# A change to a kernel

A Trainium2 kernel in raw Bass. Each change is traced through the code before it is run; then its result is given, and at the end why.

## The inputs

From the reference program:

~~~python
kernel_name = 'mk_adaln_d1_jaxref_r4_a2eb44'
~~~

The reference program's inputs, by name, type and shape:

~~~text
L0_attn_x: float32 [8, 1024, 256]
L0_attn_wq: float32 [256, 256]
L0_attn_aq: float32 [16, 256]
L0_attn_bq: float32 [256, 16]
L0_attn_wk: float32 [256, 256]
L0_attn_ak: float32 [16, 256]
L0_attn_bk: float32 [256, 16]
L0_attn_wv: float32 [256, 256]
L0_attn_av: float32 [16, 256]
L0_attn_bv: float32 [256, 16]
L0_attn_wo: float32 [256, 256]
L0_attn_ao: float32 [16, 256]
L0_attn_bo: float32 [256, 16]
L0_ffn_Wg: float32 [4, 256]
L0_ffn_bg: float32 [4]
L0_ffn_Wi: float32 [1024, 256]
L0_ffn_Wo: float32 [256, 1024]
L0_ffn_A: float32 [4, 4, 256]
L0_ffn_B: float32 [4, 1024, 4]
L0_c: float32 [8, 256]
L0_wmod: float32 [256, 1536]
~~~

## The kernel

This version passes the check below. Parts that the changes do not touch are left out, as marked.

~~~python
from contextlib import ExitStack
import concourse.bass as bass
from concourse import mybir
F32 = mybir.dt.float32
BF16 = mybir.dt.bfloat16
I32 = mybir.dt.int32
ALU = mybir.AluOpType
ACT = mybir.ActivationFunctionType
AX = mybir.AxisListType
P = 128
DH = 16
HG = 4
SPLIT = 6
Q_PARTS = (0, 0, 1, 1, 0, 2)
K_PARTS = (0, 1, 0, 1, 2, 0)
KS = SPLIT * DH
BIG = -3.0e38
LN_EPS = 1e-5
RSQRT_SEED = float(0x5F3759DF)
GATE_MIN = 0.25
DENSE = frozenset("su t1 pj vp ct op t2 rt rx mt rb fa wa ce nm".split())
GOES_ON = {"fa": "fb", "wa": "w"}
def attention_units():
    return [(c, kt) for c in range(2) for kt in range(4 * (c + 1))]
UNITS = attention_units()
NU = len(UNITS)
GROUPS = 4
MAX_BANKS = 3
SCORE_BANKS = 2
NM_UNIT = NU - 3
HALF_READ = (7, NU - 1)
VG_UNIT = 8
V_FREE = (GROUPS - 2) * NU + VG_UNIT + 1
V_NEEDED = (GROUPS - 1) * NU + VG_UNIT
def max_steps():
    steps = []
    for qt in range(8):
        if qt >= 4:
            steps += [(h, 1, qt, 0) for h in range(HG)]
        heads = {0: [4], 1: [2, 2] if qt < 4 else [2, 1, 1]}.get(qt % 4, [1] * HG)
        steps += [(sum(heads[:i]), n, qt, qt // 4) for i, n in enumerate(heads)]
    assert len(steps) % MAX_BANKS == 0
    return steps
def unit_queries(c, kt):
    q0 = max(kt * P, c * 512)
    return q0, (c + 1) * 512 - q0
def score_steps(slot, c, kt):
    n = unit_queries(c, kt)[1]
    heads = {128: 4, 256: 2}.get(n, 1)
    return [("qk", slot, c, kt, h, heads) for h in range(0, HG, heads)]
def max_keys(qt, chunk):
    return min((qt + 1) * P - chunk * 512, 512)
def pe_cost(step):
    if step[0] == "mx":
        _, _, _, heads, qt, chunk = step
        return (max_keys(qt, chunk) + P * (qt // 4 == chunk)) * heads / 2.4
    return {"ct": 300, "op": 1750, "t1": 300, "t2": 300, "rt": 1000, "rx": 200, "mt": 500, "rb": 300,
            "pj": 1750, "vp": 1750, "fa": 1950, "fb": 250, "wa": 1750, "w": 1750, "ce": 450, "nm": 850}.get(step[0], 0)
def body_plan(pre, post, lead):
    queue = []
    def put(unit, *steps):
        queue.extend((unit, (s,)) for s in steps)
    early = [("pj", w, ot, half) for ot in range(2) for half in range(2) for w in "qk"]
    early.insert(4, ("ps", 0))
    late = [("vp", i) for i in range(4)]
    if post:
        put(1, ("ce", GROUPS - 1, 1))
    if pre:
# ... lines 69 to 88 left out
        for half in range(2):
# ... lines 90 to 100 left out
    total = GROUPS * (sum(unit_cost) + sum(pe_cost(("mx", 0, *s)) for s in max_steps())) + fixed
# ... lines 102 to 116 left out
        first = sum(row_maxima[:k])
        mx = [("mx", (g + 1) % 2, *s) for s in max_steps()[first:first + row_maxima[k]]] if more else []
# ... lines 119 to 154 left out
def relus_covered(steps):
    steps = list(steps)
    for i in range(len(steps) - 1):
        if steps[i][0] == steps[i + 1][0] == "fb":
            near = [j for j in range(i + 2, len(steps)) if steps[j][0] in ("mx", "qk")]
            if near:
                steps.insert(i + 1, steps.pop(near[0]))
    return steps
def hidden_quads(half):
    return [(("fa", half, ft), ("fa", half, ft + 1), ("fb", half, ft), ("fb", half, ft + 1))
            for ft in range(0, 8, 2)]
# ... lines 166 to 173 left out
    mx = [("mx", 0, *s) for s in max_steps()]
# ... lines 175 to 179 left out
def epilogue_plan():
    plan = [("xl",), ("ce", GROUPS - 1, 1)] + [("ct", i) for i in range(4)] + [("op", i) for i in range(4)]
    plan += [("ls2",), ("ln2",)] + [("t2", i) for i in range(4)] + [("rt",), ("rx",), ("ro",)]
    plan += [("mt", v) for v in range(2)] + [("rb", half) for half in range(2)]
    for half in range(2):
        for quad in hidden_quads(half):
            plan += quad
        plan += [s for t in range(4) for s in (("wa", half, t), ("w", half, t))]
    return plan
N_PROJECTION_SETUP = 9
N_SETUP = 19
def tallied(step, bank):
# ... lines 192 to 208 left out
    return names
def with_banks(plan, first):
    n, steps, open_at = first, [], {}
    for s in plan:
# ... lines 213 to 222 left out
def walk(eng, batches, run, late=None):
# ... lines 224 to 229 left out
            def done(name, now=dict(counts)):
                return now.get(name, 0)
# ... lines 232 to 246 left out
    phase(epilogue_plan(), batches)
def after(eng, sem, value):
    if value > 0:
        eng.wait_ge(sem, value)
def adaln_block(nc, x, wq, aq, bq, wk, ak, bk, wv, av, bv, wo, ao, bo, Wg, bg, Wi, Wo, A, Bm, c, wmod, out):
    NB, S, D = x.shape
    R = aq.shape[0]
    F = Wi.shape[0]
    E, RK, _ = A.shape
    T = S // P
    KC = D // P
    FT = F // P
    HB = S // 2
    LORA_SCALE = 1.0 / R
    SCORE_SCALE = float(DH) ** -0.5
    assert (S, D, R, F, E * RK, NB) == (1024, 256, DH, 1024, DH, 8)
    x_t = x.rearrange("b (t p) d -> b p t d", p=P)
    out_t = out.rearrange("b (t p) d -> b t p d", p=P)
    with ExitStack() as ctx:
        def sb(name, shape, dt=F32):
            return ctx.enter_context(nc.sbuf_tensor(name, shape, dt))
        def sem(name):
            return ctx.enter_context(nc.semaphore(name))
        ident = sb("ident", [P, P])
        ident_b = sb("ident_b", [P, P], BF16)
        causal_b = sb("causal_b", [P, P], BF16)
        w_t = sb("w_t", [P, 4, KC, D])
        wi_t = sb("wi_t", [P, KC, F])
        wo_t = sb("wo_t", [P, FT, D])
        rout_t = sb("rout_t", [P, KC, 32])
        b_stack = sb("b_stack", [P, F], BF16)
        bg_b = sb("bg_b", [P, E])
        prio = sb("prio", [P, T, E])
        mod_t = sb("mod_t", [P, NB, 8])
        mod1 = sb("mod1", [P, 4])
        mod2 = sb("mod2", [P, 4])
        gates_b = sb("gates_b", [P, 2 * D])
        xin = sb("xin", [P, T, D])
# ... lines 285 to 293 left out
        q_st = sb("q_st", [P, 2, HG, S], BF16)
        k_st = sb("k_st", [P, 2, HG, S], BF16)
# ... lines 296 to 328 left out
        bt_pad = qp_f[:, 2048:2048 + 4 * D].rearrange("p (m d) -> p m d", m=4)
# ... lines 330 to 343 left out
        st = ctx.enter_context(nc.psum_tensor("st", [P, SCORE_BANKS, HB], F32))
        ov = ctx.enter_context(nc.psum_tensor("ov", [P, HB], F32))
        mxs = ctx.enter_context(nc.psum_tensor("mxs", [P, MAX_BANKS, HB], F32))
        dense = ctx.enter_context(nc.psum_tensor("dense", [P, 2, HB], F32))
        def dense_bank(bank):
            db = dense[:, bank or 0, :]
            return db, db.bitcast(BF16)
        of_group = [s[2:5] for u in UNITS for s in score_steps(0, *u)]
        assert len(of_group) % SCORE_BANKS == 0
        def score_bank(ch, kt, h0):
            return of_group.index((ch, kt, h0)) % SCORE_BANKS
        def evacuated(eng, done):
            for i in range(2):
                after(eng, dense_free[i], done(f"bank{i}"))
        q_d, k_d = (nc.dram_tensor(f"{w}_parts_scratch", [2, P, 3, S], BF16, kind="Internal").ap() for w in "qk")
        gates_d = nc.dram_tensor("gates_scratch", [NB, 2 * D], F32, kind="Internal").ap()
        projections_in = sem("projections_in")
        ffn_in = sem("ffn_in")
        cond_in = sem("cond_in")
        wmod_in = sem("wmod_in")
        expert_in = sem("expert_in")
        zeroed = sem("zeroed")
        consts_ready = sem("consts_ready")
        ones_ready = sem("ones_ready")
        gates_out = sem("gates_out")
        setup_chain = sem("setup_chain")
        cond_exp = sem("cond_exp")
        xin_in = sem("xin_in")
        x1_in = sem("x1_in")
        gates_in = sem("gates_in")
        norm1_ready = sem("norm1_ready")
        norm2_ready = sem("norm2_ready")
        norm_chain = sem("norm_chain")
        dense_full = sem("dense_full")
        dense_free = [sem(f"dense_free{i}") for i in range(2)]
        base_full = sem("base_full")
        relu_done = sem("relu_done")
        part1_ready = sem("part1_ready")
        rest_ready = sem("rest_ready")
        part2_ready = sem("part2_ready")
        part3_ready = sem("part3_ready")
        stack_in = [[sem(f"stack_in{s}{half}") for half in range(2)] for s in range(2)]
        parts_out = [sem(f"parts_out{i}") for i in range(2)]
        max_full = sem("max_full")
        max_free = sem("max_free")
        negm_split = sem("negm_split")
        negm_ready = sem("negm_ready")
        negm_hi = sem("negm_hi")
        m_row_in = sem("m_row_in")
        scores_ready = sem("scores_ready")
        exp_done = sem("exp_done")
        fenced = sem("fenced")
        masked = sem("masked")
        vg_ready = sem("vg_ready")
# ... lines 398 to 409 left out
        WNAMES = "qkvo"
        NORM_LINKS = 2 * T + 1 + 2 + 3 * 3
        ROUTE_LINKS = 23
        block = ctx.enter_context(nc.Block())
        @block.sync
        def _(sp):
            sp.dma_start(c_raw[0:NB, :], c).then_inc(cond_in, 16)
            sp.dma_start(wmod_sb, wmod.rearrange("(k p) n -> p k n", p=P)).then_inc(wmod_in, 16)
            sp.dma_start(xin[:, :, :], x_t[0]).then_inc(xin_in, 16)
            sp.wait_ge(zeroed, 2)
            for m, (w, a, b) in enumerate(((wq, aq, bq), (wk, ak, bk), (wv, av, bv), (wo, ao, bo))):
                sp.dma_start(w_raw[:, m], w.rearrange("(t p) d -> p t d", p=P)).then_inc(projections_in, 16)
                sp.dma_start(a_pad[0:R, m], a).then_inc(projections_in, 16)
                sp.dma_start(b_raw[:, m], b.rearrange("(t p) r -> p t r", p=P)).then_inc(projections_in, 16)
            sp.dma_start(r_raw[0:E, :], Wg).then_inc(ffn_in, 16)
            sp.dma_start(r_raw[E:E + DH, :], A.rearrange("e r d -> (e r) d")).then_inc(expert_in, 16)
            sp.dma_start(wi_raw, Wi.rearrange("(t p) d -> p t d", p=P)).then_inc(ffn_in, 16)
            sp.dma_start(wo_raw, Wo.rearrange("(t p) f -> p t f", p=P)).then_inc(ffn_in, 16)
            for e in range(E):
                sp.dma_start(eb_raw[:, :, e * RK:(e + 1) * RK],
                             Bm[e].rearrange("(t p) r -> p t r", p=P)).then_inc(expert_in, 16)
            sp.dma_start(bg_b[:, :], bg.partition_broadcast(P)).then_inc(ffn_in, 16)
            def run(step, done, it, bank):
                kind, *a = step
                db, db_b = dense_bank(bank)
                if kind == "xin":
                    after(sp, dense_full, done("full"))
                    sp.dma_start(xin[:, :, :], x_t[(it + 2) % NB]).then_inc(xin_in, 16)
                elif kind == "xl":
                    sp.wait_ge(out_ready, done("w") + 1)
                    sp.dma_start(x1[:, :, :], x_t[it - 1]).then_inc(x1_in, 16)
                    sp.wait_ge(gates_out, 16)
                    sp.dma_start(gates_b[:, :], gates_d[it - 1].partition_broadcast(P)).then_inc(gates_in, 16)
                elif kind == "ps":
                    ot = a[0]
                    sp.wait_ge(part3_ready, done("pj"))
                    for s in range(2):
                        for half in range(2):
                            after(sp, stack_in[s][half], done(f"rs{s}{half}") * (2 * SPLIT * 16))
                    for dst, src in ((q_d, q_part), (k_d, k_part)):
                        sp.dma_start(dst[ot], src[:, ot, :, :]).then_inc(parts_out[ot], 16)
                elif kind == "rs":
                    slot, half, g = a
                    ot, lower = divmod(g, 2)
                    after(sp, scores_ready, done("qk"))
                    sp.wait_ge(parts_out[ot], done(f"ps{ot}") * (2 * 16))
                    rows = slice(lower * HG * DH, (lower + 1) * HG * DH)
                    cols = slice(half * HB, (half + 1) * HB)
                    for s in range(SPLIT):
                        for dst, src, part in ((q_st, q_d, Q_PARTS[s]), (k_st, k_d, K_PARTS[s])):
                            heads = src[ot, rows, part, cols].rearrange("(j d) n -> d j n", j=HG)
                            sp.dma_start(dst[s * DH:(s + 1) * DH, slot, :, cols],
                                         heads).then_inc(stack_in[slot][half], 16)
                elif kind == "nm":
                    sp.wait_ge(dense_free[bank], done(f"bank{bank}") + 1)
                    for j in range(HG):
                        sp.dma_start(q_st[KS:KS + 2, a[0], j, :], m_row[2 * j:2 * j + 2, :]).then_inc(m_row_in, 16)
                elif kind == "w":
                    half, t = a
                    sp.wait_ge(out_ready, done("w") + 2)
                    sp.dma_start(out_t[it - 1, 4 * half + t], ob[:, t % 2, :]).then_inc(out_done[t % 2], 16)
            walk(sp, NB, run)
            for s in out_done:
                sp.wait_ge(s, 16 * (NB * T // 2 + 1))
        @block.gpsimd
        def _(pool):
            nc.gpsimd.memset(fence[:, 0:3], 0.0).then_inc(consts_ready, 1)
            nc.gpsimd.memset(a_pad, 0.0).then_inc(zeroed, 1)
            nc.gpsimd.memset(r_raw[0:32, :], 0.0).then_inc(zeroed, 1)
            nc.gpsimd.memset(bt_pad, 0.0).then_inc(zeroed, 1)
            nc.gpsimd.memset(ident[:, :], 0.0).then_inc(zeroed, 1)
            nc.gpsimd.memset(causal_b[:, :], 0.0).then_inc(zeroed, 1)
            pool.wait_ge(zeroed, 5)
            nc.gpsimd.affine_select(out=ident[:, :], in_=ident[:, :], compare_op=ALU.not_equal, fill=1.0,
                                    base=0, pattern=[[-1, P]], channel_multiplier=1).then_inc(zeroed, 1)
            pool.wait_ge(zeroed, 6)
            nc.gpsimd.tensor_copy(ident_b[:, :], ident[:, :]).then_inc(consts_ready, 1)
            nc.gpsimd.affine_select(out=causal_b[:, :], in_=causal_b[:, :], compare_op=ALU.is_ge, fill=BIG,
                                    base=0, pattern=[[-1, P]], channel_multiplier=1).then_inc(consts_ready, 1)
            nc.gpsimd.memset(v_g[:, :, :, :, :], 0.0).then_inc(zeroed, 1)
            pool.wait_ge(zeroed, 7)
            nc.gpsimd.memset(v_g[:, :, :, :, DH:DH + 1], 1.0).then_inc(consts_ready, 1)
            for e in range(E):
                nc.gpsimd.memset(prio[:, :, e:e + 1], float(E - e)).then_inc(consts_ready, 1)
            pool.wait_ge(consts_ready, 8)
            nc.gpsimd.memset(k_st[KS:KS + 2, :, :, :], 1.0).then_inc(ones_ready, 1)
            pool.wait_ge(ones_ready, 1)
            for i in range(2):
                nc.gpsimd.memset(ob[:, i, :], 0.0).then_inc(out_done[i], 16)
            nc.gpsimd.memset(fence[:, 0:1], 0.0).then_inc(out_ready, 1)
            def run(step, done, it, bank):
                kind, *a = step
                if kind == "qk":
                    slot, ch, kt, h0, heads = a
                    if kt // 4 == ch and h0 + heads == HG:
                        par = UNITS.index((ch, kt)) % 2
                        pool.wait_ge(exp_done, done("qk") + 1)
                        after(pool, fenced, done("qk diagonal"))
                        nc.gpsimd.tensor_tensor(fence[:, 0:1], fence[:, 1:2], fence[:, 2:3],
                                                ALU.mult).then_inc(fenced, 1)
                        tri = probs[:, par, :, 0:P]
                        nc.gpsimd.affine_select(
                            out=tri, in_=tri, compare_op=ALU.is_ge, fill=0.0, base=0,
                            pattern=[[0, HG], [1, P]], channel_multiplier=-1).then_inc(masked, 1)
                elif kind == "pj":
                    which, ot, half = a
                    dst = (q_part if which == "q" else k_part)[:, ot, :, half * HB:(half + 1) * HB]
                    par = 0 if which == "q" else 1
                    pool.wait_ge(part2_ready, done("pj") + 1)
                    nc.gpsimd.tensor_tensor(dst[:, 2, :], rest[:, par, :], dst[:, 1, :],
                                            ALU.subtract).then_inc(part3_ready, 1)
                elif kind == "fb":
                    half, ft = a
                    pool.wait_ge(dense_free[bank], done(f"bank{bank}"))
                    nc.gpsimd.tensor_tensor(hid[:, ft, :], hid[:, ft, :], second[:, ft % 2, :],
                                            ALU.add).then_inc(hid_ready, 1)
                elif kind == "w":
                    half, t = a
                    pool.wait_ge(dense_free[bank], done(f"bank{bank}"))
                    nc.gpsimd.tensor_tensor(ob[:, t % 2, :], ob[:, t % 2, :], x1[:, 4 * half + t, :],
                                            ALU.add).then_inc(out_ready, 1)
            walk(pool, NB, run)
        @block.tensor
        def _(pe):
            def setup(i, db, db_b):
                if i == 0:
                    pe.wait_ge(consts_ready, 8)
                    pe.wait_ge(setup_chain, 3)
                    for k in range(KC):
                        last = nc.tensor.transpose(db[:, k * NB:(k + 1) * NB], c_sil[0:NB, k * P:(k + 1) * P],
                                                   ident[0:NB, 0:NB])
                elif i == 1:
                    pe.wait_ge(wmod_in, 16)
                    for n, piece in enumerate((0, 1, 2, 3, 6, 7, 8, 9)):
                        for k in range(KC):
                            last = nc.tensor.matmul(db[:, n * NB:(n + 1) * NB],
                                                    wmod_sb[:, k, piece * P:(piece + 1) * P], cond_t[:, k, :],
                                                    start=(k == 0), stop=(k == KC - 1))
                elif i == 2:
                    for n, piece in enumerate((2, 5)):
                        for k in range(KC):
                            last = nc.tensor.matmul(db[0:NB, n * D:(n + 1) * D], cond_t[:, k, :],
                                                    wmod_sb[:, k, piece * D:(piece + 1) * D],
                                                    start=(k == 0), stop=(k == KC - 1))
                elif i <= 4:
                    pe.wait_ge(projections_in, 12 * 16)
                    for n in range(2):
                        for t in range(KC):
                            last = nc.tensor.matmul(db[0:R, n * D + t * P:n * D + (t + 1) * P],
                                                    b_raw[:, 2 * (i - 3) + n, t, :], ident[:, :],
                                                    start=True, stop=True)
                elif i <= 8:
                    m = i - 5
                    for k in range(KC):
                        for t in range(KC):
                            o = db[:, k * D + t * P:k * D + (t + 1) * P]
                            nc.tensor.matmul(o, w_raw[:, m, t, k * P:(k + 1) * P], ident[:, :],
                                             start=True, stop=False)
                            last = nc.tensor.matmul(o, a_pad[:, m, k * P:(k + 1) * P],
                                                    bt_pad[:, m, t * P:(t + 1) * P], start=False, stop=True)
                elif i <= 12:
                    pe.wait_ge(ffn_in, 4 * 16)
                    pe.wait_ge(ones_ready, 1)
                    k, half = divmod(i - 9, 2)
                    for t in range(4):
                        last = nc.tensor.transpose(db[:, t * P:(t + 1) * P],
                                                   wi_raw[:, 4 * half + t, k * P:(k + 1) * P], ident[:, :])
                elif i <= 16:
                    for n in range(2):
                        for t in range(KC):
                            ft = 2 * (i - 13) + n
                            last = nc.tensor.transpose(db[:, n * D + t * P:n * D + (t + 1) * P],
                                                       wo_raw[:, t, ft * P:(ft + 1) * P], ident[:, :])
                elif i == 17:
                    pe.wait_ge(expert_in, 16 * (1 + E))
                    for k in range(KC):
                        last = nc.tensor.transpose(db[:, k * 32:(k + 1) * 32], r_raw[0:32, k * P:(k + 1) * P],
                                                   ident[0:32, 0:32])
                elif i == 18:
                    pe.wait_ge(setup_chain, 17)
                    for t in range(FT):
                        last = nc.tensor.transpose(db_b[0:KS, t * P:(t + 1) * P],
                                                   eb_w[:, t].rearrange("p s n -> p (s n)"), ident_b[:, :])
                return last
            def turned(db, f):
                for t in range(4):
                    last = nc.tensor.transpose(db[:, t * P:(t + 1) * P], f(t), ident[:, :])
                return last
            def run(step, done, it, bank):
                kind, *a = step
                db, db_b = dense_bank(bank)
                if kind == "mx":
                    slot, h0, heads, qt, chunk = a
                    n = max_keys(qt, chunk)
                    k0 = chunk * HB
                    bank_m = max_steps().index(tuple(a[1:])) % MAX_BANKS
                    after(pe, max_free, done("mx") - MAX_BANKS + 1)
                    for part in range(1 + qt // 4):
                        pe.wait_ge(stack_in[slot][part], done(f"rs{slot}{part}") * (2 * SPLIT * 16))
                    for j in range(heads):
                        last = nc.tensor.matmul(mxs[:, bank_m, j * n:(j + 1) * n],
                                                q_st[0:KS, slot, h0 + j, qt * P:(qt + 1) * P],
                                                k_st[0:KS, slot, h0 + j, k0:k0 + n], start=True, stop=True)
                        if qt // 4 == chunk:
                            last = nc.tensor.matmul(mxs[:, bank_m, (j + 1) * n - P:(j + 1) * n], ident_b[:, :],
                                                    causal_b[:, :], start=False, stop=True, skip_group_check=True)
                    last.then_inc(max_full, 1)
                elif kind == "qk":
                    slot, ch, kt, h0, heads = a
                    q0, n = unit_queries(ch, kt)
                    if (ch, kt, h0) == (*UNITS[0], 0):
                        pe.wait_ge(m_row_in, done("nm") * (HG * 16))
                    after(pe, exp_done, done("qk") - SCORE_BANKS + 1)
                    for j in range(heads):
                        last = nc.tensor.matmul(st[:, score_bank(ch, kt, h0), j * n:(j + 1) * n],
                                                k_st[0:KS + 2, slot, h0 + j, kt * P:(kt + 1) * P],
                                                q_st[0:KS + 2, slot, h0 + j, q0:q0 + n], start=True, stop=True)
                    last.then_inc(scores_ready, 1)
                elif kind == "pv":
                    slot, ch, kt = a
                    q0, n = unit_queries(ch, kt)
                    par = UNITS.index((ch, kt)) % 2
                    if kt == 0:
                        after(pe, ov_free, done("ov"))
                        pe.wait_ge(vg_ready, done("vg"))
                    pe.wait_ge(exp_done, done("scored") + len(score_steps(slot, ch, kt)))
                    if kt // 4 == ch:
                        pe.wait_ge(masked, done("pv diagonal") + 1)
                    for j in range(HG):
                        last = nc.tensor.matmul(ov[32 * j:32 * j + 32, HB - n:HB], v_g[:, slot, kt, j, :],
# ... lines 640 to 642 left out
                elif kind == "fb":
                    half, ft = a
                    pe.wait_ge(relu_done, done("fb") + 1)
                    nc.tensor.matmul(db[:, :], b_stack[0:KS, ft * P:(ft + 1) * P],
                                     low_st[0:KS, 1, half * HB:(half + 1) * HB], start=False, stop=True,
                                     skip_group_check=True).then_inc(dense_full, 1)
                elif kind == "w":
                    half, t = a
                    for ft in range(FT // 2, FT):
                        if t == 0 and ft in (FT // 2, FT - 2):
                            pe.wait_ge(hid_ready, done("fb") - (2 if ft < FT - 2 else 0))
                        last = nc.tensor.matmul(db[:, 0:D], hid[:, ft, t * P:(t + 1) * P], wo_t[:, ft, :],
                                                start=False, stop=(ft == FT - 1))
                    last.then_inc(dense_full, 1)
                elif kind in DENSE:
# ... lines 658 to 664 left out
                    elif kind == "t1":
                        k, half = divmod(a[0], 2)
                        pe.wait_ge(norm1_ready, done("ln1"))
                        last = turned(db, lambda t: xin[:, 4 * half + t, k * P:(k + 1) * P])
                    elif kind == "t2":
                        k, half = divmod(a[0], 2)
                        pe.wait_ge(norm2_ready, done("ln2"))
                        last = turned(db, lambda t: x2n[:, 4 * half + t, k * P:(k + 1) * P])
                    elif kind == "ct":
                        k, half = divmod(a[0], 2)
                        last = turned(db, lambda t: ctx_n[:, 4 * half + t, k * P:(k + 1) * P])
                    elif kind == "ce":
                        pe.wait_ge(ov_free, done("ov"))
                        last = turned(db, lambda t: o_sb[:, a[1], t * P:(t + 1) * P])
                    elif kind == "rb":
                        pe.wait_ge(route_ready, done("ro"))
                        last = turned(db, lambda t: ratio_w[:, 4 * a[0] + t, :])
                    elif kind == "mt":
                        pe.wait_ge(route_ready, done("ro"))
                        for t in range(T):
                            last = nc.tensor.transpose(db_b[0:KS, t * P:(t + 1) * P],
                                                       low_w[:, a[0], t].rearrange("p s n -> p (s n)"), ident_b[:, :])
                    elif kind == "nm":
                        pe.wait_ge(negm_split, done("ms"))
                        for t in range(T):
                            last = nc.tensor.transpose(db_b[0:2 * HG, t * P:(t + 1) * P],
# ... lines 691 to 723 left out
                    elif kind == "wa":
                        half, t = a
                        for ft in range(FT // 2):
                            if (t, ft) == (0, 0):
                                pe.wait_ge(hid_ready, done("fb") - FT // 2)
                            nc.tensor.matmul(db[:, 0:D], hid[:, ft, t * P:(t + 1) * P], wo_t[:, ft, :],
                                             start=(ft == 0), stop=False)
# ... lines 731 to 734 left out
        def _(act):
            def setup(i, db, db_b, done):
                if i == 0:
                    act.wait_ge(cond_in, 16)
                    nc.scalar.activation(c_sig[0:NB, :], c_raw[0:NB, :], ACT.Exp, scale=-1.0).then_inc(cond_exp, 1)
                act.wait_ge(dense_full, done("full") + 1)
                if i == 0:
                    return nc.scalar.copy(cond_t, db[:, 0:KC * NB].rearrange("p (k b) -> p k b", k=KC))
                if i == 1:
                    return nc.scalar.copy(mod_t[:, :, :].rearrange("p b n -> p n b"),
                                          db[:, 0:8 * NB].rearrange("p (n b) -> p n b", b=NB))
                if i == 2:
                    return nc.scalar.copy(gate_raw[0:NB, :], db[0:NB, :])
                if i <= 4:
                    return nc.scalar.mul(bt_pad[0:R, 2 * (i - 3):2 * (i - 3) + 2, :],
                                         db[0:R, :].rearrange("p (m d) -> p m d", m=2), LORA_SCALE)
                if i <= 8:
                    return nc.scalar.copy(w_t[:, i - 5, :, :], db[:, :].rearrange("p (k d) -> p k d", k=KC))
                if i <= 12:
                    k, half = divmod(i - 9, 2)
                    return nc.scalar.copy(wi_t[:, k, half * HB:(half + 1) * HB], db[:, :])
                if i <= 16:
                    return nc.scalar.copy(wo_t[:, 2 * (i - 13):2 * (i - 13) + 2, :],
                                          db[:, :].rearrange("p (k d) -> p k d", k=2))
                if i == 17:
                    return nc.scalar.copy(rout_t[:, :, :], db[:, 0:KC * 32].rearrange("p (k n) -> p k n", k=KC))
                if i == 18:
                    return nc.scalar.copy(b_stack[0:KS, :], db_b[0:KS, :])
            def run(step, done, it, bank):
                kind, *a = step
                db, db_b = dense_bank(bank)
                if kind == "qk":
# ... lines 767 to 769 left out
                    if h0 == 0:
                        after(act, pv_done, done("pv"))
                    act.wait_ge(scores_ready, done("qk") + 1)
                    nc.scalar.activation(probs[:, par, h0:h0 + heads, 0:n],
                                         st[:, score_bank(ch, kt, h0), 0:heads * n].rearrange("p (j q) -> p j q", q=n),
                                         ACT.Exp, scale=SCORE_SCALE).then_inc(exp_done, 1)
                    return
                if kind == "ov":
                    act.wait_ge(pv_done, done("pv"))
                    nc.scalar.copy(o_sb[:, a[0], :], ov[:, :]).then_inc(ov_free, 1)
                    return
                if kind == "ro":
                    act.wait_ge(route_diff, done("ro") + 1)
                    nc.scalar.activation(rv[:, 1], rv[:, 0], ACT.Exp).then_inc(route_exp, 1)
                    return
                if kind == "su":
                    setup(a[0], db, db_b, done).then_inc(dense_free[bank], 1)
                    if a[0] == 5:
                        act.wait_ge(setup_chain, 10)
                        act.dma_start(gates_d, gate_raw[0:NB, :]).then_inc(gates_out, 16)
                    return
                if kind not in ("t1", "t2", "pj", "vp", "ct", "rt", "mt", "rb", "fa", "nm"):
                    return
                if kind == "fa":
                    half, ft = a
                    act.wait_ge(base_full, done("fa") + 1)
                    nc.scalar.activation(hid[:, ft, :], db[:, :], ACT.Relu).then_inc(relu_done, 1)
                    return
                act.wait_ge(dense_full, done("full") + 1)
                if kind in ("t1", "t2"):
                    k, half = divmod(a[0], 2)
                    dst, mod = (h_t, mod1) if kind == "t1" else (c_t, mod2)
                    nc.scalar.activation(dst[:, k, half * HB:(half + 1) * HB], db[:, :], ACT.Identity,
                                         scale=mod[:, 2 + k:3 + k], bias=mod[:, k:k + 1]).then_inc(dense_free[bank], 1)
                elif kind == "pj":
                    which, ot, half = a
                    dst = (q_part if which == "q" else k_part)[:, ot, :, half * HB:(half + 1) * HB]
                    if isinstance(it, int) and it < 0:
                        act.wait_ge(gates_out, 16)
                    after(act, parts_out[ot], done(f"ps{ot}") * (2 * 16))
                    nc.scalar.copy(dst[:, 0, :], db[:, :]).then_inc(part1_ready, 1)
                elif kind == "vp":
                    after(act, vg_ready, done("vg"))
                    nc.scalar.copy(v_st[:, 2 * a[0]:2 * a[0] + 2, :],
                                   db[:, :].rearrange("p (t d) -> p t d", t=2)).then_inc(dense_free[bank], 1)
                elif kind == "ct":
                    k, half = divmod(a[0], 2)
                    nc.scalar.copy(c_t[:, k, half * HB:(half + 1) * HB], db[:, :]).then_inc(dense_free[bank], 1)
                elif kind == "rt":
                    nc.scalar.copy(rout_sb[:, :], db[:, 0:D]).then_inc(dense_free[bank], 1)
                elif kind == "mt":
                    nc.scalar.copy(low_st[0:KS, a[0], :], db_b[0:KS, :]).then_inc(dense_free[bank], 1)
                elif kind == "rb":
                    nc.scalar.copy(ratio_b[:, a[0], :], db[:, :]).then_inc(dense_free[bank], 1)
                elif kind == "nm":
                    nc.scalar.copy(m_row[:, :], db_b[0:2 * HG, :]).then_inc(dense_free[bank], 1)
            walk(act, NB, run)
        @block.vector
        def _(dve):
            links = {"setup": 0}
            def setup_link(ins):
                links["setup"] += 1
                ins.then_inc(setup_chain, 1)
                dve.wait_ge(setup_chain, links["setup"])
            def setup_before():
                dve.wait_ge(cond_exp, 1)
                setup_link(nc.vector.tensor_scalar_add(c_sig[0:NB, :], c_sig[0:NB, :], 1.0))
                setup_link(nc.vector.reciprocal(c_sig[0:NB, :], c_sig[0:NB, :]))
                setup_link(nc.vector.tensor_tensor(c_sil[0:NB, :], c_sig[0:NB, :], c_raw[0:NB, :], ALU.mult))
                setup_link(nc.vector.memset(negm[:, :, :], 0.0))
            def setup_expert():
                dve.wait_ge(expert_in, 16 * (1 + E))
                setup_link(nc.vector.tensor_copy(eb_w[:, :, 0, :], eb_raw))
                setup_link(nc.vector.tensor_tensor(eb_rest, eb_raw, eb_w[:, :, 0, :], ALU.subtract))
                setup_link(nc.vector.tensor_copy(eb_w[:, :, 1, :], eb_rest))
                setup_link(nc.vector.tensor_tensor(eb_w[:, :, 4, :], eb_rest, eb_w[:, :, 1, :], ALU.subtract))
                setup_link(nc.vector.tensor_copy(eb_w[:, :, 2, :], eb_w[:, :, 0, :]))
                setup_link(nc.vector.tensor_copy(eb_w[:, :, 3, :], eb_w[:, :, 1, :]))
                setup_link(nc.vector.tensor_copy(eb_w[:, :, 5, :], eb_w[:, :, 0, :]))
            def setup_gates():
                dve.wait_ge(dense_free[0], 2)
                dve.wait_ge(dense_free[1], 1)
                setup_link(nc.vector.tensor_scalar_add(mod_t[:, :, 2:4], mod_t[:, :, 2:4], 1.0))
                setup_link(nc.vector.tensor_scalar_add(mod_t[:, :, 6:8], mod_t[:, :, 6:8], 1.0))
                setup_link(nc.vector.tensor_scalar(gate_sgn[0:NB, :], gate_raw[0:NB, :], 0.0, 2.0,
                                                   ALU.is_ge, ALU.mult))
                setup_link(nc.vector.scalar_tensor_tensor(
                    out=gate_abs[0:NB, :], in0=gate_raw[0:NB, :], scalar=-1.0, in1=gate_raw[0:NB, :],
                    op0=ALU.mult, op1=ALU.max))
                setup_link(nc.vector.tensor_scalar(gate_abs[0:NB, :], gate_abs[0:NB, :], GATE_MIN, None, ALU.max))
                setup_link(nc.vector.scalar_tensor_tensor(
                    out=gate_raw[0:NB, :], in0=gate_sgn[0:NB, :], scalar=-1.0, in1=gate_abs[0:NB, :],
                    op0=ALU.add, op1=ALU.mult))
            def norm_stats(src, n):
                links = n * NORM_LINKS
                for t in range(T):
                    nc.vector.bn_stats(stats[:, t, :], src[:, t, :]).then_inc(norm_chain, 1)
                dve.wait_ge(norm_chain, links + T)
                nc.vector.memset(fence[:, 3:4], 0.0)
                for t in range(T):
                    nc.vector.bn_aggr(mv[:, t, :], stats[:, t, :]).then_inc(norm_chain, 1)
            def normalise(src, dst, n, ready):
                k = [2 * T]
                def link(ins):
                    k[0] += 1
                    ins.then_inc(norm_chain, 1)
                    dve.wait_ge(norm_chain, n * NORM_LINKS + k[0])
                dve.wait_ge(norm_chain, n * NORM_LINKS + k[0])
# ... lines 878 to 892 left out
            def route(n, it):
                k = [0]
                def link(ins):
                    k[0] += 1
                    ins.then_inc(route_chain, 1)
                    dve.wait_ge(route_chain, n * ROUTE_LINKS + k[0])
                d, ex, v, sel1, d2, v2, sel2, wt = (rv[:, i] for i in range(8))
                top, s1, m2, s2, total, w1, r = (rs_[:, i] for i in range(7))
                def wide(s):
                    return s.unsqueeze(2).broadcast_to([P, T, E])
# ... lines 903 to 938 left out
                link(nc.vector.tensor_copy(stack[:, :, 0:2, :], full.unsqueeze(2).broadcast_to([P, nvt, 2, DH])))
                nc.vector.tensor_copy(stack[:, :, 4, :], full).then_inc(route_chain, 1)
                k[0] += 1
                link(nc.vector.tensor_tensor(left, full, stack[:, :, 0, :], ALU.subtract))
                link(nc.vector.tensor_copy(stack[:, :, 2:4, :], left.unsqueeze(2).broadcast_to([P, nvt, 2, DH])))
                assert k[0] == ROUTE_LINKS, k[0]
                nc.vector.tensor_tensor(stack[:, :, 5, :], left, stack[:, :, 2, :],
                                        ALU.subtract).then_inc(route_ready, 1)
            def run(step, done, it, bank):
                kind, *a = step
                db, db_b = dense_bank(bank)
                if kind == "su":
                    if a[0] == 0:
                        setup_before()
                    elif a[0] == 3:
                        setup_gates()
                        dve.wait_ge(consts_ready, 8)
                    elif a[0] == N_PROJECTION_SETUP:
                        setup_expert()
                elif kind == "ls1":
                    dve.wait_ge(xin_in, 16 * (done("ls1") + 1))
                    norm_stats(xin, done("ls1") + done("ls2"))
                elif kind == "ln1":
                    nc.vector.tensor_copy(mod1[:, :], mod_t[:, it + 1, 0:4] if isinstance(it, int)
                                          else mod_t[:, bass.ds(it + 1, 1), 0:4].rearrange("p b n -> p (b n)"))
                    normalise(xin, xin, done("ln1") + done("ln2"), norm1_ready)
                elif kind == "ls2":
                    dve.wait_ge(x1_ready, done("op"))
                    norm_stats(x1, done("ls1") + done("ls2"))
# ... lines 968 to 974 left out
                elif kind == "mx":
                    slot, h0, heads, qt, chunk = a
                    n = max_keys(qt, chunk)
                    dve.wait_ge(max_full, done("mx") + 1)
                    src = mxs[:, max_steps().index(tuple(a[1:])) % MAX_BANKS, 0:heads * n].rearrange("p (j k) -> p j k", k=n)
                    dst = negm[:, qt] if chunk == qt // 4 else negm_left[:, qt - 4]
                    nc.vector.tensor_reduce(dst[:, h0:h0 + heads], src, axis=AX.X, op=ALU.max,
                                            negate=True).then_inc(max_free, 1)
                elif kind == "vg":
                    g = a[0]
# ... lines 985 to 991 left out
                elif kind == "ms":
                    dve.wait_ge(max_free, done("mx"))
                    nc.vector.tensor_tensor(negm[:, 4:T, :], negm[:, 4:T, :], negm_left[:, :, :],
                                            ALU.min).then_inc(negm_ready, 1)
# ... lines 996 to 1021 left out
                elif kind == "op":
# ... lines 1023 to 1030 left out
                    nc.vector.tensor_tensor(
                        scaled, db[:, :].rearrange("p (t d) -> p t d", t=2),
                        gates_b[:, 0:D].unsqueeze(1).broadcast_to([P, 2, D]), ALU.mult).then_inc(dense_free[bank], 1)
                    dve.wait_ge(dense_free[bank], done(f"bank{bank}") + 1)
                    nc.vector.tensor_tensor(x1[:, 2 * i:2 * i + 2, :], x1[:, 2 * i:2 * i + 2, :], scaled,
# ... lines 1036 to 1060 left out
_INS = ["L0_attn_x", "L0_attn_wq", "L0_attn_aq", "L0_attn_bq", "L0_attn_wk", "L0_attn_ak", "L0_attn_bk",
        "L0_attn_wv", "L0_attn_av", "L0_attn_bv", "L0_attn_wo", "L0_attn_ao", "L0_attn_bo", "L0_ffn_Wg",
        "L0_ffn_bg", "L0_ffn_Wi", "L0_ffn_Wo", "L0_ffn_A", "L0_ffn_B", "L0_c", "L0_wmod"]
def kernel(**inputs):
# ... lines 1065 to 1069 left out
    for name in _INS:
        a = np.ascontiguousarray(inputs[name])
        arrays[f"in_{name}"] = a
        args.append(nc.dram_tensor(f"in_{name}", a.shape, mybir.dt.from_np(a.dtype), kind="ExternalInput").ap())
    x = inputs["L0_attn_x"]
    args.append(nc.dram_tensor("out_x", x.shape, F32, kind="ExternalOutput").ap())
# ... lines 1076 to 1079 left out
~~~

## The check

Each version is built for the chip and then run in the instruction-level simulator with its race detector on. The run must end, and the outputs must be finite and agree with the reference within bounds. A version can fail by a data race, a semaphore race, a deadlock, NaN or inf, wrong values, a read of memory that it has not written, or a refusal by the build. The simulator fills memory that was never written with NaN and refuses most reads of bytes that still belong to an earlier tile.

## Change 1, to the kernel above

~~~diff
--- before.py
+++ after.py
@@ -15,6 +15,8 @@
 K_PARTS = (0, 1, 0, 1, 2, 0)
 KS = SPLIT * DH
 BIG = -3.0e38
+ROW_QUERIES = 5
+ROW_BITS = 25
 LN_EPS = 1e-5
 RSQRT_SEED = float(0x5F3759DF)
 GATE_MIN = 0.25
@@ -53,7 +55,7 @@
 def pe_cost(step):
     if step[0] == "mx":
         _, _, _, heads, qt, chunk = step
-        return (max_keys(qt, chunk) + P * (qt // 4 == chunk)) * heads / 2.4
+        return max_keys(qt, chunk) * heads / 2.4
     return {"ct": 300, "op": 1750, "t1": 300, "t2": 300, "rt": 1000, "rx": 200, "mt": 500, "rb": 300,
             "pj": 1750, "vp": 1750, "fa": 1950, "fb": 250, "wa": 1750, "w": 1750, "ce": 450, "nm": 850}.get(step[0], 0)
 def body_plan(pre, post, lead):
@@ -269,7 +271,7 @@
             return ctx.enter_context(nc.semaphore(name))
         ident = sb("ident", [P, P])
         ident_b = sb("ident_b", [P, P], BF16)
-        causal_b = sb("causal_b", [P, P], BF16)
+        causal_rows = sb("causal_rows", [P, 2, P], BF16)
         w_t = sb("w_t", [P, 4, KC, D])
         wi_t = sb("wi_t", [P, KC, F])
         wo_t = sb("wo_t", [P, FT, D])
@@ -356,6 +358,7 @@
             for i in range(2):
                 after(eng, dense_free[i], done(f"bank{i}"))
         q_d, k_d = (nc.dram_tensor(f"{w}_parts_scratch", [2, P, 3, S], BF16, kind="Internal").ap() for w in "qk")
+        blank_d = nc.dram_tensor("blank_scratch", [2, HG * S], BF16, kind="Internal").ap()
         gates_d = nc.dram_tensor("gates_scratch", [NB, 2 * D], F32, kind="Internal").ap()
         projections_in = sem("projections_in")
         ffn_in = sem("ffn_in")
@@ -382,6 +385,9 @@
         rest_ready = sem("rest_ready")
         part2_ready = sem("part2_ready")
         part3_ready = sem("part3_ready")
+        rows_chain = sem("rows_chain")
+        blank_out = sem("blank_out")
+        blank_in = [sem(f"blank_in{s}") for s in range(2)]
         stack_in = [[sem(f"stack_in{s}{half}") for half in range(2)] for s in range(2)]
         parts_out = [sem(f"parts_out{i}") for i in range(2)]
         max_full = sem("max_full")
@@ -421,6 +427,10 @@
                 sp.dma_start(w_raw[:, m], w.rearrange("(t p) d -> p t d", p=P)).then_inc(projections_in, 16)
                 sp.dma_start(a_pad[0:R, m], a).then_inc(projections_in, 16)
                 sp.dma_start(b_raw[:, m], b.rearrange("(t p) r -> p t r", p=P)).then_inc(projections_in, 16)
+            sp.wait_ge(zeroed, 3)
+            blank = bt_pad[P // 2:P // 2 + 2].rearrange("p m d -> p (m d)").bitcast(BF16)
+            for i in range(2):
+                sp.dma_start(blank_d[:, 2 * S * i:2 * S * (i + 1)], blank).then_inc(blank_out, 16)
             sp.dma_start(r_raw[0:E, :], Wg).then_inc(ffn_in, 16)
             sp.dma_start(r_raw[E:E + DH, :], A.rearrange("e r d -> (e r) d")).then_inc(expert_in, 16)
             sp.dma_start(wi_raw, Wi.rearrange("(t p) d -> p t d", p=P)).then_inc(ffn_in, 16)
@@ -455,6 +465,11 @@
                     sp.wait_ge(parts_out[ot], done(f"ps{ot}") * (2 * 16))
                     rows = slice(lower * HG * DH, (lower + 1) * HG * DH)
                     cols = slice(half * HB, (half + 1) * HB)
+                    if half == 0:
+                        sp.wait_ge(blank_out, 2 * 16)
+                        sp.wait_ge(ones_ready, 1)
+                        sp.dma_start(q_st[KS:KS + 2, slot, :, :], blank_d.rearrange("r (j n) -> r j n", j=HG)
+                                     ).then_inc(blank_in[slot], 16)
                     for s in range(SPLIT):
                         for dst, src, part in ((q_st, q_d, Q_PARTS[s]), (k_st, k_d, K_PARTS[s])):
                             heads = src[ot, rows, part, cols].rearrange("(j d) n -> d j n", j=HG)
@@ -478,20 +493,39 @@
             nc.gpsimd.memset(r_raw[0:32, :], 0.0).then_inc(zeroed, 1)
             nc.gpsimd.memset(bt_pad, 0.0).then_inc(zeroed, 1)
             nc.gpsimd.memset(ident[:, :], 0.0).then_inc(zeroed, 1)
-            nc.gpsimd.memset(causal_b[:, :], 0.0).then_inc(zeroed, 1)
+            nc.gpsimd.memset(causal_rows[:, :, :], 0.0).then_inc(zeroed, 1)
             pool.wait_ge(zeroed, 5)
             nc.gpsimd.affine_select(out=ident[:, :], in_=ident[:, :], compare_op=ALU.not_equal, fill=1.0,
                                     base=0, pattern=[[-1, P]], channel_multiplier=1).then_inc(zeroed, 1)
             pool.wait_ge(zeroed, 6)
             nc.gpsimd.tensor_copy(ident_b[:, :], ident[:, :]).then_inc(consts_ready, 1)
-            nc.gpsimd.affine_select(out=causal_b[:, :], in_=causal_b[:, :], compare_op=ALU.is_ge, fill=BIG,
-                                    base=0, pattern=[[-1, P]], channel_multiplier=1).then_inc(consts_ready, 1)
             nc.gpsimd.memset(v_g[:, :, :, :, :], 0.0).then_inc(zeroed, 1)
             pool.wait_ge(zeroed, 7)
             nc.gpsimd.memset(v_g[:, :, :, :, DH:DH + 1], 1.0).then_inc(consts_ready, 1)
             for e in range(E):
                 nc.gpsimd.memset(prio[:, :, e:e + 1], float(E - e)).then_inc(consts_ready, 1)
-            pool.wait_ge(consts_ready, 8)
+            pool.wait_ge(consts_ready, 7)
+            q_rows, k_rows = (causal_rows[KS:P, i, :] for i in range(2))
+            links = [0]
+            def row_link(ins):
+                links[0] += 1
+                ins.then_inc(rows_chain, 1)
+                pool.wait_ge(rows_chain, links[0])
+            first = 2 * ROW_QUERIES
+            for i in range(ROW_QUERIES):
+                weight = 2.0 ** (ROW_BITS * (2 - i))
+                row_link(nc.gpsimd.affine_select(out=q_rows, in_=q_rows, compare_op=ALU.not_equal, fill=weight,
+                                                 base=first - i, pattern=[[1, P]], channel_multiplier=-ROW_QUERIES))
+                row_link(nc.gpsimd.affine_select(out=k_rows, in_=k_rows, compare_op=ALU.not_equal, fill=-1.0 / weight,
+                                                 base=first - i, pattern=[[1, P]], channel_multiplier=-ROW_QUERIES))
+            row_link(nc.gpsimd.affine_select(out=k_rows, in_=k_rows, compare_op=ALU.is_ge,
+                                             fill=-(2.0 ** (ROW_BITS * (ROW_QUERIES - 2))),
+                                             base=ROW_QUERIES - 1 - first, pattern=[[-1, P]],
+                                             channel_multiplier=ROW_QUERIES))
+            for stack, rows in ((q_st, q_rows), (k_st, k_rows)):
+                row_link(nc.gpsimd.tensor_copy(
+                    stack[KS:P, :, :, :].rearrange("p s j (t n) -> p (s j t) n", n=P),
+                    rows.unsqueeze(1).broadcast_to([P - KS, 2 * HG * T, P])))
             nc.gpsimd.memset(k_st[KS:KS + 2, :, :, :], 1.0).then_inc(ones_ready, 1)
             pool.wait_ge(ones_ready, 1)
             for i in range(2):
@@ -533,7 +567,7 @@
         def _(pe):
             def setup(i, db, db_b):
                 if i == 0:
-                    pe.wait_ge(consts_ready, 8)
+                    pe.wait_ge(consts_ready, 7)
                     pe.wait_ge(setup_chain, 3)
                     for k in range(KC):
                         last = nc.tensor.transpose(db[:, k * NB:(k + 1) * NB], c_sil[0:NB, k * P:(k + 1) * P],
@@ -606,13 +640,20 @@
                     after(pe, max_free, done("mx") - MAX_BANKS + 1)
                     for part in range(1 + qt // 4):
                         pe.wait_ge(stack_in[slot][part], done(f"rs{slot}{part}") * (2 * SPLIT * 16))
+                    if done("mx") == 0:
+                        pe.wait_ge(ones_ready, 1)
+                    pe.wait_ge(blank_in[slot], 16 * done(f"rs{slot}0"))
+                    left = n - P if qt // 4 == chunk else n
                     for j in range(heads):
-                        last = nc.tensor.matmul(mxs[:, bank_m, j * n:(j + 1) * n],
-                                                q_st[0:KS, slot, h0 + j, qt * P:(qt + 1) * P],
-                                                k_st[0:KS, slot, h0 + j, k0:k0 + n], start=True, stop=True)
-                        if qt // 4 == chunk:
-                            last = nc.tensor.matmul(mxs[:, bank_m, (j + 1) * n - P:(j + 1) * n], ident_b[:, :],
-                                                    causal_b[:, :], start=False, stop=True, skip_group_check=True)
+                        if left:
+                            last = nc.tensor.matmul(mxs[:, bank_m, j * n:j * n + left],
+                                                    q_st[0:KS, slot, h0 + j, qt * P:(qt + 1) * P],
+                                                    k_st[0:KS, slot, h0 + j, k0:k0 + left], start=True, stop=True)
+                        if left < n:
+                            last = nc.tensor.matmul(mxs[:, bank_m, j * n + left:(j + 1) * n],
+                                                    q_st[:, slot, h0 + j, qt * P:(qt + 1) * P],
+                                                    k_st[:, slot, h0 + j, qt * P:(qt + 1) * P],
+                                                    start=True, stop=True)
                     last.then_inc(max_full, 1)
                 elif kind == "qk":
                     slot, ch, kt, h0, heads = a
@@ -806,6 +847,7 @@
                     dst = (q_part if which == "q" else k_part)[:, ot, :, half * HB:(half + 1) * HB]
                     if isinstance(it, int) and it < 0:
                         act.wait_ge(gates_out, 16)
+                        act.wait_ge(blank_out, 2 * 16)
                     after(act, parts_out[ot], done(f"ps{ot}") * (2 * 16))
                     nc.scalar.copy(dst[:, 0, :], db[:, :]).then_inc(part1_ready, 1)
                 elif kind == "vp":
@@ -952,7 +994,7 @@
                         setup_before()
                     elif a[0] == 3:
                         setup_gates()
-                        dve.wait_ge(consts_ready, 8)
+                        dve.wait_ge(consts_ready, 7)
                     elif a[0] == N_PROJECTION_SETUP:
                         setup_expert()
                 elif kind == "ls1":
~~~

### Trace

1. Hunks in order.
- Constants ROW_QUERIES=5 and ROW_BITS=25 are added; `pe_cost` for "mx" drops the mask term (a planning weight).
- `causal_b` [P,P] becomes `causal_rows` [P,2,P] BF16.
- New DRAM tensor `blank_d` [2, HG*S]; new semaphores `rows_chain`, `blank_out`, `blank_in[2]`.
- SP setup waits `zeroed` 3 and sends two DMAs from `bt_pad[64:66]` to `blank_d`.
- SP "rs" with half 0 adds a DMA into `q_st[KS:KS+2, slot, :, :]`.
- Pool builds mask rows and copies them to partitions 96..127 of `q_st` and `k_st`; `consts_ready` goes from 8 to 7 in Pool, PE and DVE.
- PE "mx" uses a 128-row matmul for the diagonal block and waits on `ones_ready` and `blank_in`.
- ACT "pj" waits `blank_out` in the prologue.

2. Constant counts. The old `consts_ready` total was fence 1, ident_b 1, causal 1, v_g 1 and E prio memsets, 8 in all, so E=4. Removing the causal select leaves 7, and all three printed waits say 7. `zeroed` still reaches 5, 6, 7 with the same positions. The growth of `causal_rows` is 256 bytes a partition.

3. Mask arithmetic: does it mask correctly? With p counted from partition 96, the `not_equal` select fills where 10-i-5p+n=0, so n=5p-10+i. For p=0 and 1 no column is hit; p=2 holds queries 0..4; p=27 holds 125..127; p=28..31 hold none. Weights are 2^50, 2^25, 1, 2^-25, 2^-50; `k_rows` gets -1/weight. The last select keeps where -6-n+5p>=0, so n<=5p-6, and later keys get -2^75.
 - Query i against key i' of its own block: -2^(25(i'-i)). A later key gets at most -2^25; the same key gets -1; an earlier key at most -2^-25 in magnitude.
 - Query against a later block: at weakest 2^-50 * -2^75 = -2^25; at strongest -2^125, finite in fp32.
 The diagonal score is lowered by 1, so the row maximum may be low by at most 1. That value is only a softmax shift, and exp(0.25) is harmless. All weights are powers of two, exact in BF16. The arithmetic stands.

4. Rows 96 and 97 in the diagonal matmul. In k these first hold -2^75 and are then memset to 1.0 by `memset(k_st[KS:KS+2, ...], 1.0)`, after `row_link` has waited for the copy. In q they must be zero during "mx", because "nm" writes the row maxima there: `sp.dma_start(q_st[KS:KS + 2, a[0], j, :], m_row[...])`. Hence the blank DMA. Partitions 96..127 start on a quadrant; the view `p s j (t n) -> p (s j t) n` is contiguous, 2*4*8=64 by 128, matching the broadcast.

5. Does the source of the blank hold zeros? `zeroed` 3 is reached once a_pad, r_raw and bt_pad are set, so partitions 64 and 65 of bt_pad are zero. ACT setup writes only `bt_pad[0:R]`, R=16. 4*D=1024 fp32 make 2048 BF16 columns, twice, so 4096=HG*S. bt_pad is a view of `qp_f`; the first "pj" overwrite by ACT waits `blank_out` 32, and the later writers of those parts follow ACT. `blank_out` 32 is also the full count of both DMAs before rs reads `blank_d`. This chain is closed.

6. Does PE see the blank? `pe.wait_ge(blank_in[slot], 16 * done(f"rs{slot}0"))` matches one DMA per half-0 rs per slot, in full multiples of 16. `ones_ready` covers partitions 98..127 for the first "mx". PSUM: for qt=0, n=128, left=0, so only the diagonal matmul runs; for qt=3, n=512, left=384, and columns 384..511 start separately. Later `start=True` flags clear only bits, and finished columns keep their data as the Trainium skill's PSUM page says. No accumulation remains open across them.

7. Does the blank overwrite maxima still in use? The readers are the qk matmuls: `q_st[0:KS + 2, slot, h0 + j, q0:q0 + n]`. UNITS holds c=0, kt 0..3 (units 0..3), then c=1, kt 0..7 (units 4..11), NU=12. Units 4..11 all read queries in columns 512..1023, rows 96 and 97 included: unit 8 takes q0=512, n=512; unit 11 takes q0=896, n=128.
 The rs guard is `after(sp, scores_ready, done("qk"))`: it covers only qk steps already walked when rs appears in the plan. So the position of the half-0 rs decides.

8. Where is the half-0 rs? The placing lines of body_plan are left out, but printed facts bound it. `HALF_READ = (7, NU - 1)`: unit 7 is (1,3), the last to read keys 0..511, and queries 0..511 end at unit 3; unit 11 is the last reader of half 1. These are precisely the last reads of the two halves in a slot. During group g, `("mx", (g + 1) % 2, *s)` fills maxima for the next group, finishing before NM_UNIT=9, so the slot's rs must have been launched in group g-1 or very early in g. A half-0 reload released after unit 7 of group g-1 goes to slot (g+1)%2=(g-1)%2, the very slot that units 8..11 of group g-1 still read.

9. Following that position. Say g-1=0, slot 0. rs(0, half 0, group 2) is walked after unit 7; `scores_ready` covers qk through there. The data DMAs touch columns `cols`=0..511 of rows 0..95, disjoint from units 8..11, whose keys and queries lie in 512..1023. The new DMA is not sliced by `cols`: it writes `q_st[KS:KS + 2, slot, :, :]`, all 1024 columns. PE units 8..11 read rows 96 and 97 of columns 512..1023 and wait on `exp_done`, not on `blank_in`; the m_row wait applies only at UNITS[0]. SP holds no wait for units 8..11. So the write and those reads are unordered. Where the write lands first, the shift is zero instead of the maximum, and the two parts of one softmax row are scaled differently.

10. Remaining order: blank against the next "nm" write. PE's mx waits `blank_in`, then max, split, transpose and ACT copy lead to `dense_free`, which SP's "nm" awaits. Closed. Blank against the Pool copy of mask rows: `sp.wait_ge(ones_ready, 1)`. Closed. Left-out aliases around the q_st allocation are not judged.

11. Weighing. Mask values, counts and zero source hold. The one fault is the full-width blank under a guard fit for half 0; it depends on the unseen placement, which HALF_READ and the max schedule strongly indicate. The forecast is a data race on q_st rows 96..97, columns 512..1023, met before any comparison of values.

Verdict before the run: it fails with a data race (chance of passing: 20 in 100).

### Result

The version failed with a data race.

~~~text
RaceCondition: Single-core race (core 0)
WRITE(q_st) without proper synchronization with prior op READ(q_st) which is PE instruction #373, but this WRITE is only synchronized with PE instructions through #366. The current op is SDMA packets on HWDGE queue of SP (qSPDynamicHW) engines 0,1 (#86 on engine 0).
Prior Instruction I-3860 :  PE Matmult wait:S[exp_done]>=26 out=[dt.float32@st_set+512:[[1024, 128], [1, 512]]] in=[dt.bfloat16@q_st_set+512:[[8192, 98], [1, 512]], dt.bfloat16@k_st_set+512:[[8192, 98], [1, 128]]] start_tensor_calc=True stop_tensor_calc=True tile_size=(128, 128) tile_position=(0, 0)  update:S[scores_ready]++1
Current Instruction I-161 :  SP DMACopy wait:S[ones_ready]>=1 out=[dt.bfloat16@q_st_set+786432:[[8192, 2], [1, 4096]]] in=[dt.bfloat16@blank_scratch_set:[[4096, 2], [1, 4096]]] queue=qSPDynamicHW mode=Copy oob_is_err=True cce_op=AluOpType.bypass single_packet=False ant_dge_precooked=True  update:S[blank_in0]+=16
~~~

## Trying a fix

Steps 7 and 9 found it: I-3860 is unit 8's first score matmul (27 earlier steps, hence `exp_done` 26; query offset 512), and I-161 blanks all 4096 columns. Each half's reload must blank only its own `cols`, with a semaphore per half, as `stack_in` has.

~~~diff
--- before.py
+++ after.py
@@ -388,5 +388,5 @@
         rows_chain = sem("rows_chain")
         blank_out = sem("blank_out")
-        blank_in = [sem(f"blank_in{s}") for s in range(2)]
+        blank_in = [[sem(f"blank_in{s}{half}") for half in range(2)] for s in range(2)]
         stack_in = [[sem(f"stack_in{s}{half}") for half in range(2)] for s in range(2)]
         parts_out = [sem(f"parts_out{i}") for i in range(2)]
@@ -466,9 +466,9 @@
                     rows = slice(lower * HG * DH, (lower + 1) * HG * DH)
                     cols = slice(half * HB, (half + 1) * HB)
-                    if half == 0:
-                        sp.wait_ge(blank_out, 2 * 16)
-                        sp.wait_ge(ones_ready, 1)
-                        sp.dma_start(q_st[KS:KS + 2, slot, :, :], blank_d.rearrange("r (j n) -> r j n", j=HG)
-                                     ).then_inc(blank_in[slot], 16)
+                    sp.wait_ge(blank_out, 2 * 16)
+                    sp.wait_ge(ones_ready, 1)
+                    sp.dma_start(q_st[KS:KS + 2, slot, :, cols],
+                                 blank_d.rearrange("r (j n) -> r j n", j=HG)[:, :, cols]
+                                 ).then_inc(blank_in[slot][half], 16)
                     for s in range(SPLIT):
                         for dst, src, part in ((q_st, q_d, Q_PARTS[s]), (k_st, k_d, K_PARTS[s])):
@@ -641,7 +641,7 @@
                     for part in range(1 + qt // 4):
                         pe.wait_ge(stack_in[slot][part], done(f"rs{slot}{part}") * (2 * SPLIT * 16))
+                        pe.wait_ge(blank_in[slot][part], done(f"rs{slot}{part}") * 16)
                     if done("mx") == 0:
                         pe.wait_ge(ones_ready, 1)
-                    pe.wait_ge(blank_in[slot], 16 * done(f"rs{slot}0"))
                     left = n - P if qt // 4 == chunk else n
                     for j in range(heads):
~~~

Each blank now covers the query columns of its own reload, so the `scores_ready` guard that protects the q data protects rows 96 and 97 too. The "mx" waits cover half 1 for `qt >= 4`, which orders its blank before "nm". Two semaphores and one DMA per half-1 reload are added. The risk is a fault in left-out lines, or in the mask values, that the race hid; the counts follow `stack_in`, so a pass is likely. Chance of passing: 82 in 100.

The patched version passed the check.

The pass confirms that blanks cut to `cols`, counted per half, remove the race and that no second fault met by the check lay behind it; the patched version was not run on a chip. The patch cures the fault: SP gains no wait for units 8 to 11, so the early half-0 reload can still overlap them. It keeps the mask rows and gives up the single blank for one per half.

## Why change 1 failed

A reload's wait covers only the score steps already walked, so a write placed under that wait alone has to stay out of the columns that later steps of the slot still read. Before the change the q reload wrote rows 0 to 95 of `cols` alone, and in SP's "run" only "nm" wrote rows 96 and 97.

The rule is in the code; the Trainium skill's architecture page calls unsynced concurrent access to the same memory a real hazard. The outputs can be wrong on a chip too: zeros landing early change the softmax shift for part of a row (not run).

The trace in hindsight. The verdict was right, and step 9 decided it: the DMA "is not sliced by `cols`" while later units still read the upper columns. Deciding steps that hold are 7 and 9.

Step 8 rested on left-out lines: it inferred the place of "rs" from `HALF_READ` and the plan of "mx". The failing run settles that doubt, since the reload was found unordered with unit 8. The patched version keeps the mask rows and the zero source, so its pass supports steps 3 to 5 in the simulator; it replaces the per-slot `blank_in` count of step 6 by one per half.

To carry over. When a write is added to a step that reloads one half of a buffer, compare its full extent with what that step's wait has released; a full-width write under a half-width guard can reach columns that later steps still read.
